# Embedding gather, bilinear field-pair interactions and a three-layer scoring tower

A Trainium2 kernel in raw Bass, and a series of changes to it. Each change is traced through the code, then its result is given.

For each of four batch tiles the GPSIMD engine gathers embedding rows, the Scalar engine duplicates them into `twice`, and the Tensor engine transposes each field into one of three PSUM `x_banks`. The Scalar engine copies a bank to `xt` and to a rounded `x_hi`, the Vector engine writes the remainder to `x_lo`, and the Tensor engine multiplies both by the split pair kernels into two `y_banks`. The Vector engine multiplies each result by `xt` into `prod`, and `ones_strip` matmuls sum the products into `acc`, which the Scalar engine evacuates for the sync engine to store. The Scalar, Vector and Tensor engines walk one list, `ORDER`, in which each picks out its own steps; semaphores, some seeded with one tile's count, order everything between engines. After the last tile the stored sums and the dense inputs run through three matmul layers.

## The inputs

The reference program's inputs, by name, type and shape:

~~~text
dense_ctx: float32 [2048, 16]
ids: int32 [2048, 32]
tbl_0: float32 [1000, 64]
tbl_1: float32 [125000, 64]
tbl_2: float32 [1250, 64]
tbl_3: float32 [12500, 64]
tbl_4: float32 [12500, 64]
tbl_5: float32 [1250, 64]
tbl_6: float32 [1000, 64]
tbl_7: float32 [1000, 64]
tbl_8: float32 [12500, 64]
tbl_9: float32 [12500, 64]
tbl_10: float32 [125000, 64]
tbl_11: float32 [12500, 64]
tbl_12: float32 [125000, 64]
tbl_13: float32 [12500, 64]
tbl_14: float32 [1250, 64]
tbl_15: float32 [1000, 64]
tbl_16: float32 [1250, 64]
tbl_17: float32 [1250, 64]
tbl_18: float32 [12500, 64]
tbl_19: float32 [1000, 64]
tbl_20: float32 [12500, 64]
tbl_21: float32 [1000, 64]
tbl_22: float32 [1000, 64]
tbl_23: float32 [1000, 64]
tbl_24: float32 [1000, 64]
tbl_25: float32 [1000, 64]
tbl_26: float32 [1250, 64]
tbl_27: float32 [1250, 64]
tbl_28: float32 [1000, 64]
tbl_29: float32 [1000, 64]
tbl_30: float32 [1000, 64]
tbl_31: float32 [1000, 64]
W_top1: float32 [544, 512]
b_top1: float32 [512]
W_top2: float32 [512, 256]
b_top2: float32 [256]
W_top3: float32 [256, 1]
L0_rec_kernels: float32 [496, 64, 64]
~~~

## The kernel

This version passes the check below.

~~~python
import concourse.bass as bass
from concourse import mybir
from contextlib import ExitStack, nullcontext
P = 128
BATCH, FIELDS, DIM = 2048, 32, 64
DENSE = 16
N1, N2 = 512, 256
COUPLES = FIELDS // 2
FIELD_QUADS = FIELDS // 4
TILE = 512
TILES = BATCH // TILE
ROWSETS = TILE // P
GATHER_SLOTS = 4
Y_SLOTS = 2
X_BANKS = 3
PROD_SLOTS = 4
QUADS = 4
STACK_SLOTS = 4
UNITS_PER_CHUNK = 64
RAW_CHUNKS = 16
RAW_SLOTS = 4
RAW_PLACE = [3, 2, 1, 0, 3, 2, 1, 0, 2, 1, 0, 2, 1, 0, 1, 0]
def interaction_units():
    units = []
    for quad in range(FIELD_QUADS - 1, -1, -1):
        a, b, c, d = range(4 * quad, 4 * quad + 4)
        above = range(COUPLES - 1, 2 * quad + 1, -1)
        units += [(i, m) for i in (d, c, b) for m in above]
        units += [(b, COUPLES), (c, COUPLES + 1)]
        units += [(a, m) for m in (*above, 2 * quad + 1)]
    for j in range(0, len(units), 2):
        if units[j][1] > units[j + 1][1]:
            units[j], units[j + 1] = units[j + 1], units[j]
    return units
def couple_fields(i, m):
    first = 4 * (i // 4)
    if m == COUPLES:
        return first, first + 3
    if m == COUPLES + 1:
        return first + 1, first + 3
    return 2 * m, 2 * m + 1
UNITS = interaction_units()
PAIRS = FIELDS * (FIELDS - 1) // 2
BLOCKS = 2 * len(UNITS)
CHUNKS = -(-len(UNITS) // UNITS_PER_CHUNK)
RAW_BLOCKS = BLOCKS // RAW_CHUNKS
def last_product(wanted):
    return max(u // 2 for u, unit in enumerate(UNITS) if wanted(*unit))
def last_of_step(i):
    return last_product(lambda a, _: a == i)
def last_of_couple(m):
    return last_product(lambda a, b: b == m or b >= COUPLES and a // 4 == m // 2)
def last_of_quad(quad):
    return last_product(lambda a, b: a // 4 == quad and b >= COUPLES)
def first_of_step(i):
    return min(u for u, unit in enumerate(UNITS) if unit[0] == i) // 2
def stack_slot(f):
    return STACK_SLOTS - 1 if f == 0 else (FIELDS - 2 - f) % STACK_SLOTS
def slot_before(f):
    g = f + 1
    while g % FIELDS == FIELDS - 1 or stack_slot(g % FIELDS) != stack_slot(f):
        g += 1
    return g if g < FIELDS else g - 2 * FIELDS
N_PROD = len(UNITS) // 2
N_GROUPS = N_PROD // 2
GROUPS_PER_CHUNK = UNITS_PER_CHUNK // QUADS
FIELDS_AT = first_of_step(0)
AHEAD = 6
START = [
    *[("split k", r) for r in range(5)],
    ("double", 31), ("double", 30), ("split k", 5), ("copy", 31), ("copy", 30), ("high", 30),
    ("split k", 6), ("low", 30), ("split k", 7), ("double", 29), ("double", 28), ("split k", 8),
    ("copy", 29), ("high", 29), ("copy", 28), ("high", 28), ("low", 29), ("low", 28),
    ("split k", 9), ("extra", 7), ("split k", 10), ("double", 27), ("double", 26), ("split k", 11),
    ("copy", 27), ("copy", 26), ("split k", 12), ("double", 25), ("double", 24), ("split k", 13)]
RAW_STARTED = sum(what[0] == "split k" for what in START)
SHORT_STEPS = 16
assert N_PROD % Y_SLOTS == 0 and N_PROD % PROD_SLOTS == 0 and (FIELDS + 1) % X_BANKS == 0
def plan():
    first = FIELDS - 1 - STACK_SLOTS
    lows, extras = {}, []
    def low_after(j, latest):
        if j < SHORT_STEPS:
            return j
        after = j + 1 + j % 2
        while lows.get(after):
            after += 2
        return max(j, min(after, latest))
    order = [("high", first), ("low", first)]
    group = 0
    for j in range(N_PROD):
        if j == FIELDS_AT:
            order.append(("fields",))
        order.append(("product", j))
        if j % 2 == 0 and j // 2 < RAW_CHUNKS - RAW_STARTED:
            order.append(("split k", RAW_STARTED + j // 2))
        if j == FIELDS_AT + 1:
            order.append(("read fields",))
        for i in range(FIELDS - 2, 0, -1):
            if max(map(last_of_step, range(i, FIELDS - 1))) == j:
                for f in range(first - 1, -1, -1):
                    if slot_before(f) == i:
                        order.append(("high", f))
                        lows.setdefault(low_after(j, first_of_step(f) - 1), []).append(f)
                if i - 5 >= 0:
                    for pending in lows.values():
                        if i - 5 + X_BANKS in pending:
                            pending.remove(i - 5 + X_BANKS)
                            order.append(("low", i - 5 + X_BANKS))
                    order.append(("transpose", i - 5))
                if i == FIELDS - 3:
                    order.append(("extra", FIELD_QUADS - 2))
                elif i % 4 == 3 and i // 4 < FIELD_QUADS - 2:
                    extras.append(("extra", i // 4))
        order += [("low", f) for f in lows.pop(j, ())]
        if j % 2 == 1 and j >= 3:
            order.append(("sum", group))
            group += 1
            order += extras
            extras = []
        for n, step in enumerate((1, 2, 3, 4, 6)):
            if j == FIELDS_AT + step:
                f = 2 * FIELDS - 1 - n
                order.append(("transpose", f))
                if 1 <= n < STACK_SLOTS:
                    order.append(("high", f))
                    lows.setdefault(low_after(j, N_PROD - 1), []).append(f)
                if n == 3:
                    order.append(("extra", 2 * FIELD_QUADS - 1))
    order.append(("transpose", 2 * FIELDS - AHEAD))
    order.append(("sum", group))
    assert not lows
    return order
ORDER = plan()
def z_row(u):
    c, r = divmod(u, UNITS_PER_CHUNK)
    s, q = divmod(r, QUADS)
    return c, 32 * q + 2 * s
def field_row(f):
    s, q = divmod(f // 2, QUADS)
    return 32 * q + 2 * s + f % 2
def ends_chunk(g):
    return g % GROUPS_PER_CHUNK == GROUPS_PER_CHUNK - 1 or g == N_GROUPS - 1
DENSE_ROW = 2 * (COUPLES // QUADS)
EVACS = [*range(CHUNKS - 1), CHUNKS, CHUNKS - 1]
N_EVACS = len(EVACS)
J1, J2 = N1 // P, N2 // P
MLP_STEPS = [(layer, b, j) for layer, n in ((1, J1), (2, J2), (3, 1)) for b in range(2) for j in range(n)]
MLP = len(MLP_STEPS)
MLP_PASSES = TILES // 2
def mlp_at(layer, b, j):
    return MLP_STEPS.index((layer, b, j))
def tower_program(nc, dense_t, ids, tables, pair_k, w1, b1, w2, b2, w3, sums, out):
    f32, f32r, i32 = mybir.dt.float32, mybir.dt.float32r, mybir.dt.int32
    ACT = mybir.ActivationFunctionType
    ALU = mybir.AluOpType
    with ExitStack() as ctx:
        def sb(name, shape, dt):
            return ctx.enter_context(nc.sbuf_tensor(name, shape, dt))
        def bank(name, shape):
            return ctx.enter_context(nc.psum_tensor(name, shape, f32))
        def sem(name):
            return ctx.enter_context(nc.semaphore(name))
        k_split = sb("k_split", [P, BLOCKS, DIM], f32r)
        x_hi = sb("x_hi", [P, STACK_SLOTS, TILE], f32r)
        x_lo = sb("x_lo", [P, STACK_SLOTS, TILE], f32r)
        xt = sb("xt", [P, COUPLES + 2, TILE], f32)
        prod = sb("prod", [P, PROD_SLOTS, 2 * TILE], f32)
        rows = sb("rows", [P, GATHER_SLOTS, ROWSETS, 2, DIM], f32)
        twice = sb("twice", [P, 2, ROWSETS, 2, DIM], f32)
        sums_sb = sb("sums_sb", [P, TILE], f32)
        ids_now = sb("ids_now", [P, ROWSETS * FIELDS], i32)
        ones_strip = sb("ones_strip", [P, 62], f32)
        ident = sb("ident", [P, P], f32)
        b1_sb = sb("b1_sb", [P, J1], f32)
        b2_sb = sb("b2_sb", [P, J2], f32)
        w3_sb = sb("w3_sb", [P, J2], f32)
        xt_flat = xt[:, :, :].rearrange("p m b -> p (m b)")
        raw_cols = RAW_BLOCKS * DIM
        raw = [xt_flat[0:DIM, r * raw_cols:(r + 1) * raw_cols].rearrange("p (k e) -> p k e", e=DIM)
               for r in range(RAW_SLOTS)]
        prod_flat = prod[:, :, :].rearrange("p s b -> p (s b)").rearrange("p (s b) -> p s b", b=TILE)
        rows_flat = rows[:, :, :, :, :].rearrange("p s c h d -> p (s c h d)").rearrange(
            "p (s b) -> p s b", b=TILE)
        w1_sb = xt[:, COUPLES - CHUNKS - 1:COUPLES, :]
        w2_sb = twice[:, :, :, :, :].rearrange("p h c a d -> p (h c a d)").rearrange("p (k n) -> p k n", k=J1)
        h_in_first = COUPLES - 2 * (CHUNKS + 1)
        h_in = [xt[:, h_in_first:h_in_first + CHUNKS + 1, :], prod_flat[:, 0:CHUNKS + 1, :]]
        h1 = [xt[:, J2:J2 + J1, :], rows_flat]
        h2 = [xt[:, 0:J2, :], prod_flat[:, CHUNKS + 1:CHUNKS + 1 + J2, :]]
        y_sb = [prod_flat[0:1, CHUNKS + 1 + J2, :], sums_sb[0:1, :]]
        y_banks = [bank(f"y{i}", [P, 2, TILE]) for i in range(Y_SLOTS)]
        acc = bank("acc", [P, TILE])
        x_banks = [bank(f"x{i}", [P, TILE]) for i in range(X_BANKS)]
        mlp_bank = [y_banks[b // 2][:, b % 2, :] for b in range(2 * Y_SLOTS)] + \
            [x[:] for x in x_banks] + [acc[:]]
        ids_loaded = sem("ids_loaded")
        ident_zeroed = sem("ident_zeroed")
        strip_zeroed = sem("strip_zeroed")
        consts_made = sem("consts_made")
        raw_loaded = [sem(f"raw_loaded{r}") for r in range(RAW_SLOTS)]
        k_high = sem("k_high")
        k_ready = sem("k_ready")
        pool_passed = sem("pool_passed")
        act_passed = sem("act_passed")
        gathered = [sem(f"gathered{s}") for s in range(GATHER_SLOTS)]
        doubled = sem("doubled")
        transposed = sem("transposed")
        xt_copied = sem("xt_copied")
        high_made = sem("high_made")
        extra_made = sem("extra_made")
        x_free = sem("x_free")
        y_full = sem("y_full")
        y_free = sem("y_free")
        summed = sem("summed")
        fields_summed = sem("fields_summed")
        acc_read = sem("acc_read")
        stored = sem("stored")
        small_loaded = sem("small_loaded")
        weights_loaded = sem("weights_loaded")
        h_loaded = [sem(f"h_loaded{b}") for b in range(2)]
        mlp_done = sem("mlp_done")
        mlp_read = sem("mlp_read")
        out_stored = [sem(f"out_stored{b}") for b in range(2)]
        block = ctx.enter_context(nc.Block())
        def before(t, n):
            return (t + 1) * n
        ROWS_IN = COUPLES // GATHER_SLOTS * ROWSETS * 2 * 16
        def raw_slot(r):
            return RAW_PLACE[r], RAW_PLACE[:r].count(RAW_PLACE[r])
        def left(slot):
            return max(r for r in range(RAW_CHUNKS) if RAW_PLACE[r] == slot) + 1
        def nth(f):
            return FIELDS - 1 - f
        X_USES = FIELDS
        def freed(t, f):
            return X_USES * t + nth(f)
        def in_tile(t, f):
            return (t, f) if f < FIELDS else (t + 1, f - FIELDS)
        def guard(engine, t, f):
            return engine.If(t < TILES - 1) if f >= FIELDS else nullcontext()
        @block.gpsimd
        def _(pool):
            pool.memset(ident[:], 0.0).then_inc(ident_zeroed, 1)
            pool.wait_ge(ident_zeroed, 1)
            pool.affine_select(out=ident[:], in_=ident[:], compare_op=ALU.not_equal, fill=1.0, base=0,
                               pattern=[[-1, P]], channel_multiplier=1).then_inc(consts_made, 1)
            with pool.Fori(0, TILES) as t:
                pool.dma_start(ids_now[:], ids[:, bass.ds(t, 1), :].rearrange("p o n -> p (o n)")
                               ).then_inc(ids_loaded, 16)
                pool.wait_ge(ids_loaded, 16 * (t + 1))
                pool.sem_inc(pool_passed, 1)
                for k in range(COUPLES):
                    m, s = COUPLES - 1 - k, k % GATHER_SLOTS
                    pool.wait_ge(doubled, before(t, FIELDS) + 2 * (k - GATHER_SLOTS) + 2)
                    pool.sem_inc(pool_passed, 1)
                    for h in (1, 0):
                        for c in range(ROWSETS):
                            f = 2 * m + h
                            pool.indirect_dma_start(
                                out=rows[:, s, c, h, :], out_offset=None, in_=tables[f],
                                in_offset=bass.IndirectOffsetOnAxis(
                                    ap=ids_now[:, c * FIELDS + f:c * FIELDS + f + 1], axis=0)
                            ).then_inc(gathered[s], 16)
                for s in range(GATHER_SLOTS):
                    pool.wait_ge(gathered[s], before(t, ROWS_IN))
                    pool.sem_inc(pool_passed, 1)
        @block.sync
        def _(sp):
            for r in range(RAW_CHUNKS):
                s, used = raw_slot(r)
                if used:
                    sp.wait_ge(k_ready, max(q for q in range(r) if raw_slot(q)[0] == s) + 1)
                sp.dma_start(raw[s],
                             pair_k[:, r * raw_cols:(r + 1) * raw_cols].rearrange("p (k e) -> p k e", e=DIM)
                             ).then_inc(raw_loaded[s], 16)
            sp.dma_start(b1_sb[:], b1).then_inc(small_loaded, 16)
            sp.dma_start(b2_sb[:], b2).then_inc(small_loaded, 16)
            sp.dma_start(w3_sb[:], w3).then_inc(small_loaded, 16)
            def store_sums(t, n):
                if EVACS[n] == CHUNKS:
                    sp.wait_ge(x_free, X_USES * (t + 1))
                else:
                    sp.wait_ge(acc_read, before(t, CHUNKS) + EVACS[n] + 1)
                sp.dma_start(sums[EVACS[n], :, bass.ds(t * TILE, TILE)], sums_sb[:]).then_inc(stored, 16)
            with sp.Fori(0, TILES - 1) as t:
                for n in range(N_EVACS):
                    store_sums(t, n)
            t = TILES - 1
            for n in range(N_EVACS - 1):
                store_sums(t, n)
            sp.wait_ge(transposed, TILES * FIELDS)
            sp.dma_start(w2_sb, w2).then_inc(weights_loaded, 16)
            sp.wait_ge(y_free, before(t, N_PROD) + last_of_couple(COUPLES - CHUNKS - 1) + 1)
            sp.dma_start(w1_sb, w1).then_inc(weights_loaded, 16)
            def load_h(n, b):
                cols = bass.ds(n * TILE, TILE)
                lo, hi = DENSE_ROW, DENSE_ROW + DENSE
                sp.dma_start(h_in[b][:, 0:CHUNKS, :], sums[0:CHUNKS, :, cols].rearrange("c p b -> p c b")
                             ).then_inc(h_loaded[b], 16)
                sp.dma_start(h_in[b][0:lo, CHUNKS, :], sums[CHUNKS, 0:lo, cols]).then_inc(h_loaded[b], 16)
                sp.dma_start(h_in[b][lo:hi, CHUNKS, :], dense_t[:, cols]).then_inc(h_loaded[b], 16)
                sp.dma_start(h_in[b][hi:P, CHUNKS, :], sums[CHUNKS, hi:P, cols]).then_inc(h_loaded[b], 16)
            sp.wait_ge(y_free, before(t, N_PROD) + last_of_couple(h_in_first) + 1)
            sp.wait_ge(stored, 16 * (N_EVACS + 1))
            load_h(0, 0)
            store_sums(t, N_EVACS - 1)
            sp.wait_ge(summed, before(t, N_GROUPS) + N_GROUPS)
            sp.wait_ge(stored, 16 * (TILES * N_EVACS + 1))
            load_h(1, 1)
            with sp.Fori(1, MLP_PASSES) as i:
                for b in range(2):
                    sp.wait_ge(mlp_done, i * MLP + mlp_at(1, b, J1 - 1) + 1)
                    load_h(2 * i + b, b)
        @block.scalar
        def _(act):
            act.sem_inc(acc_read, CHUNKS)
            act.sem_inc(stored, 16)
            act.sem_inc(doubled, FIELDS)
            act.sem_inc(mlp_read, MLP)
            for b in range(2):
                act.sem_inc(out_stored[b], 16)
            def double(t, f):
                k, s = nth(f) // 2, nth(f) // 2 % GATHER_SLOTS
                act.wait_ge(gathered[s], ROWS_IN * t + (k // GATHER_SLOTS + 1) * (ROWSETS * 32))
                nc.scalar.copy(twice[:, f % 2, :, :, :],
                               rows[:, s, :, f % 2:f % 2 + 1, :].to_broadcast([P, ROWSETS, 2, DIM])
                               ).then_inc(doubled, 1)
            def copy_field(t, f):
                act.wait_ge(transposed, FIELDS * t + nth(f) + 1)
                act.wait_ge(y_free, before(t, N_PROD) - N_PROD + last_of_couple(f // 2) + 1)
                part = slice(DIM * (f % 2), DIM * (f % 2) + DIM)
                nc.scalar.copy(xt[part, f // 2, :], x_banks[nth(f) % X_BANKS][part, :]).then_inc(xt_copied, 1)
            def make_high(t, f):
                g = slot_before(f)
                act.wait_ge(y_full, before(t, N_PROD) + (last_of_step(g) if g >= 0 else
                                                         last_of_step(g + FIELDS) - N_PROD) + 1)
                nc.scalar.copy(x_hi[:, stack_slot(f), :], x_banks[nth(f) % X_BANKS][:]
                               ).then_inc(high_made, 1)
            def make_extra(t, quad):
                last = last_of_quad(quad + 1) if quad < FIELD_QUADS - 1 else last_of_quad(0) - N_PROD
                act.wait_ge(y_free, before(t, N_PROD) + last + 1)
                act.wait_ge(xt_copied, FIELDS * t + nth(4 * quad) + 1)
                nc.scalar.copy(xt[0:DIM, COUPLES, :], xt[0:DIM, 2 * quad, :]).then_inc(extra_made, 1)
                nc.scalar.copy(xt[0:DIM, COUPLES + 1, :], xt[DIM:P, 2 * quad, :]).then_inc(extra_made, 1)
                nc.scalar.copy(xt[DIM:P, COUPLES:COUPLES + 2, :],
                               xt[DIM:P, 2 * quad + 1:2 * quad + 2, :].to_broadcast([DIM, 2, TILE])
                               ).then_inc(extra_made, 1)
            def k_high_part(r):
                s, used = raw_slot(r)
                act.wait_ge(raw_loaded[s], 16 * (used + 1))
                nc.scalar.copy(k_split[0:DIM, r * RAW_BLOCKS:(r + 1) * RAW_BLOCKS, :], raw[s]
                               ).then_inc(k_high, 1)
            for what, n in START:
                if what == "split k":
                    k_high_part(n)
                elif what == "double":
                    double(0, n)
                elif what == "copy":
                    if n == FIELDS - 1:
                        act.wait_ge(k_ready, left(3))
                    copy_field(0, n)
                elif what == "high":
                    make_high(0, n)
                elif what == "extra":
                    make_extra(0, n)
            act.wait_ge(k_ready, left(2))
            with act.Fori(0, TILES) as t:
                for what in ORDER:
                    if what[0] == "transpose":
                        f = what[1]
                        with guard(act, t, f):
                            copy_field(*in_tile(t, f))
                        with guard(act, t, f if f >= 2 else FIELDS):
                            double(*in_tile(t, f - 2 if f >= 2 else f - 2 + 2 * FIELDS))
                    elif what[0] == "split k":
                        with act.If(t < 1):
                            k_high_part(what[1])
                            if what[1] == RAW_CHUNKS - 1:
                                act.wait_ge(k_ready, RAW_CHUNKS)
                                act.sem_inc(act_passed, 1)
                    elif what[0] == "extra":
                        with guard(act, t, 4 * what[1]):
                            make_extra(*((t, what[1]) if what[1] < FIELD_QUADS else
                                         (t + 1, what[1] - FIELD_QUADS)))
                    elif what[0] == "high":
                        with guard(act, t, what[1]):
                            make_high(*in_tile(t, what[1]))
                    elif what[0] == "sum" and ends_chunk(what[1]):
                        act.wait_ge(summed, before(t, N_GROUPS) + what[1] + 1)
                        n = EVACS.index(what[1] // GROUPS_PER_CHUNK)
                        act.wait_ge(stored, 16 * (t * N_EVACS + n + 1))
                        nc.scalar.copy(sums_sb[:], acc[:]).then_inc(acc_read, 1)
            act.wait_ge(y_free, before(TILES - 1, N_PROD) + N_PROD)
            act.wait_ge(summed, before(TILES - 1, N_GROUPS) + N_GROUPS)
            act.wait_ge(stored, 16 * (TILES * N_EVACS + 1))
            act.wait_ge(small_loaded, 48)
            with act.Fori(0, MLP_PASSES) as i:
                for n, (layer, b, j) in enumerate(MLP_STEPS):
                    act.wait_ge(mlp_done, before(i, MLP) + n + 1)
                    src = mlp_bank[n % 8]
                    if layer == 1:
                        nc.scalar.activation(h1[b][:, j, :], src, ACT.Relu, bias=b1_sb[:, j:j + 1]
                                             ).then_inc(mlp_read, 1)
                    elif layer == 2:
                        nc.scalar.activation(h2[b][:, j, :], src, ACT.Relu, bias=b2_sb[:, j:j + 1]
                                             ).then_inc(mlp_read, 1)
                    else:
                        act.wait_ge(out_stored[b], 16 * (i + 1))
                        nc.scalar.copy(y_sb[b], src[0:1, :]).then_inc(mlp_read, 1)
                        act.wait_ge(mlp_read, before(i, MLP) + n + 1)
                        act.dma_start(out[0:1, bass.ds((2 * i + b) * TILE, TILE)], y_sb[b]
                                      ).then_inc(out_stored[b], 16)
            for b in range(2):
                act.wait_ge(out_stored[b], 16 * (MLP_PASSES + 1))
        @block.vector
        def _(dve):
            dve.memset(ones_strip[:], 0.0).then_inc(strip_zeroed, 1)
            dve.wait_ge(strip_zeroed, 1)
            dve.memset(ones_strip[0:DIM, 30:31], 1.0).then_inc(consts_made, 1)
            dve.memset(ones_strip[DIM:P, 31:32], 1.0).then_inc(consts_made, 1)
            dve.sem_inc(y_free, N_PROD)
            def k_low_part(r):
                blocks = slice(r * RAW_BLOCKS, (r + 1) * RAW_BLOCKS)
                dve.wait_ge(k_high, r + 1)
                nc.vector.tensor_tensor(k_split[DIM:P, blocks, :], raw[raw_slot(r)[0]],
                                        k_split[0:DIM, blocks, :], ALU.subtract).then_inc(k_ready, 1)
            def make_low(t, f):
                x = x_banks[nth(f) % X_BANKS]
                dve.wait_ge(xt_copied, FIELDS * t + nth(f) + 1)
                dve.wait_ge(high_made, (FIELDS - 1) * t + nth(f))
                nc.vector.tensor_tensor(x_lo[:, stack_slot(f), :], x[:], x_hi[:, stack_slot(f), :],
                                        ALU.subtract).then_inc(x_free, 1)
            def multiply(t, j):
                dve.wait_ge(y_full, before(t, N_PROD) + j + 1)
                dve.wait_ge(summed, before(t, N_GROUPS) + (j - PROD_SLOTS) // 2 + 1)
                for a, m in UNITS[2 * j:2 * j + 2]:
                    if m >= COUPLES:
                        dve.wait_ge(extra_made, 3 * (FIELD_QUADS * t + FIELD_QUADS - a // 4))
                m0, m1 = UNITS[2 * j][1], UNITS[2 * j + 1][1]
                x = xt[:, m0:m1 + 1:m1 - m0, :] if m1 > m0 else xt[:, m0:m0 + 1, :].to_broadcast([P, 2, TILE])
                nc.vector.tensor_tensor(prod[:, j % PROD_SLOTS, :].rearrange("p (a b) -> p a b", a=2),
                                        y_banks[j % Y_SLOTS][:, :, :], x, ALU.mult).then_inc(y_free, 1)
            def read_fields(t):
                dve.wait_ge(fields_summed, t + 1)
                dve.wait_ge(stored, 16 * (t * N_EVACS + CHUNKS))
                nc.vector.tensor_copy(sums_sb[:], x_banks[FIELDS % X_BANKS][:]).then_inc(x_free, 1)
            for what, n in START:
                if what == "split k":
                    k_low_part(n)
                elif what == "low":
                    make_low(0, n)
            with dve.Fori(0, TILES) as t:
                for what in ORDER:
                    if what[0] == "product":
                        multiply(t, what[1])
                    elif what[0] == "read fields":
                        read_fields(t)
                    elif what[0] == "split k":
                        with dve.If(t < 1):
                            k_low_part(what[1])
                    elif what[0] == "low":
                        with guard(dve, t, what[1]):
                            make_low(*in_tile(t, what[1]))
        @block.tensor
        def _(pe):
            pe.sem_inc(y_full, N_PROD)
            pe.sem_inc(summed, N_GROUPS)
            pe.sem_inc(mlp_done, MLP)
            pe.wait_ge(consts_made, 3)
            def transpose_field(t, f):
                pe.wait_ge(doubled, before(t, FIELDS) + nth(f) + 1)
                if nth(f) == X_BANKS:
                    pe.wait_ge(xt_copied, FIELDS * t + 1)
                elif not isinstance(t, int) or nth(f) > X_BANKS:
                    pe.wait_ge(x_free, X_USES * t + nth(f) - X_BANKS + (nth(f) < X_BANKS))
                for c in range(ROWSETS):
                    last = nc.tensor.transpose(x_banks[nth(f) % X_BANKS][:, P * c:P * c + P],
                                               twice[:, f % 2, c, :, :].rearrange("p a d -> p (a d)"), ident[:])
                last.then_inc(transposed, 1)
            def multiply_units(t, j):
                y = y_banks[j % Y_SLOTS]
                pe.wait_ge(y_free, before(t, N_PROD) + j - Y_SLOTS + 1)
                for a in range(2):
                    u = 2 * j + a
                    i = UNITS[u][0]
                    if j == first_of_step(i):
                        pe.wait_ge(x_free, freed(t, i))
                    if u == 0 or (2 * u + 1) // RAW_BLOCKS > (2 * u - 1) // RAW_BLOCKS:
                        pe.wait_ge(k_ready, (2 * u + 1) // RAW_BLOCKS + 1)
                    k_unit = k_split[:, 2 * u:2 * u + 2, :].rearrange("p a e -> p (a e)")
                    for x, first in ((x_hi, True), (x_lo, False)):
                        last = nc.tensor.matmul(y[:, a, :], k_unit, x[:, stack_slot(i), :],
                                                start=first, stop=not first)
                last.then_inc(y_full, 1)
            def sum_group(t, g):
                c, s = divmod(g, GROUPS_PER_CHUNK)
                if s == 0:
                    pe.wait_ge(acc_read, before(t, CHUNKS) + c)
                pe.wait_ge(y_free, before(t, N_PROD) + 2 * g + 2)
                for q in range(QUADS):
                    last = nc.tensor.matmul(
                        acc[32 * q:32 * q + 32, :], ones_strip[:, 30 - 2 * s:62 - 2 * s],
                        prod[:, (2 * g + q // 2) % PROD_SLOTS, (q % 2) * TILE:(q % 2 + 1) * TILE],
                        start=s == 0, stop=ends_chunk(g))
                last.then_inc(summed, 1)
            def sum_fields(t):
                pe.wait_ge(x_free, freed(t, 0))
                for s in range(COUPLES // QUADS):
                    for q in range(QUADS):
                        last = nc.tensor.matmul(x_banks[FIELDS % X_BANKS][32 * q:32 * q + 32, :],
                                                ones_strip[:, 30 - 2 * s:62 - 2 * s],
                                                xt[:, QUADS * s + q, :],
                                                start=s == 0, stop=s == COUPLES // QUADS - 1)
                last.then_inc(fields_summed, 1)
            for f in range(FIELDS - 1, FIELDS - 1 - AHEAD, -1):
                transpose_field(0, f)
            with pe.Fori(0, TILES) as t:
                for what in ORDER:
                    if what[0] == "transpose":
                        with guard(pe, t, what[1]):
                            transpose_field(*in_tile(t, what[1]))
                    elif what[0] == "product":
                        multiply_units(t, what[1])
                    elif what[0] == "sum":
                        sum_group(t, what[1])
                    elif what[0] == "fields":
                        sum_fields(t)
            pe.wait_ge(y_free, before(TILES - 1, N_PROD) + N_PROD)
            pe.wait_ge(weights_loaded, 32)
            pe.wait_ge(small_loaded, 48)
            with pe.Fori(0, MLP_PASSES) as i:
                for n, (layer, b, j) in enumerate(MLP_STEPS):
                    if layer == 1 and j == 0:
                        pe.wait_ge(h_loaded[b], 64 * (i + 1))
                    elif layer == 2 and j == 0:
                        pe.wait_ge(mlp_read, before(i, MLP) + mlp_at(1, b, J1 - 1) + 1)
                    elif layer == 3:
                        pe.wait_ge(mlp_read, before(i, MLP) + mlp_at(2, b, J2 - 1) + 1)
                    if n == 7:
                        pe.wait_ge(acc_read, before(TILES - 1, CHUNKS) + CHUNKS)
                    held = n - 8 if n >= 8 else max(x for x in range(MLP) if x % 8 == n) - MLP
                    pe.wait_ge(mlp_read, before(i, MLP) + held + 1)
                    w, x, k = ((w1_sb, h_in, CHUNKS + 1), (w2_sb, h1, J1), (None, h2, J2))[layer - 1]
                    dst = mlp_bank[n % 8] if layer < 3 else mlp_bank[n % 8][0:1, :]
                    for c in range(k):
                        lhs = w3_sb[:, c:c + 1] if layer == 3 else w[:, c, j * P:(j + 1) * P]
                        last = nc.tensor.matmul(dst, lhs, x[b][:, c, :], start=c == 0, stop=c == k - 1)
                    last.then_inc(mlp_done, 1)
def kernel(**inputs):
    import numpy as np
    import concourse.bacc as bacc
    from concourse.bass_utils import run_bass_kernel_spmd
    f32 = mybir.dt.float32
    nc = bacc.Bacc("TRN2", target_bir_lowering=False, num_devices=1)
    arrays = {}
    def dram_in(name, a):
        a = np.ascontiguousarray(a)
        arrays[name] = a
        return nc.dram_tensor(name, a.shape, mybir.dt.from_np(a.dtype), kind="ExternalInput").ap()
    ids = np.asarray(inputs["ids"]).reshape(TILES, ROWSETS, P, FIELDS).transpose(2, 0, 1, 3)
    ids = ids.reshape(P, TILES, ROWSETS * FIELDS)
    index = {}
    for i in range(FIELDS):
        for j in range(i + 1, FIELDS):
            index[(i, j)] = len(index)
    pair_k = np.asarray(inputs["L0_rec_kernels"])
    k = np.zeros((DIM, BLOCKS, DIM), pair_k.dtype)
    w_top1 = np.asarray(inputs["W_top1"])
    w1 = np.zeros((CHUNKS + 1, P, N1), w_top1.dtype)
    for u, (i, m) in enumerate(UNITS):
        c, row = z_row(u)
        for h, f in enumerate(couple_fields(i, m)):
            pair = index[(min(i, f), max(i, f))]
            k[:, 2 * u + h] = pair_k[pair] if i < f else pair_k[pair].T
            w1[c, row + h] = w_top1[FIELDS + pair]
    for f in range(FIELDS):
        w1[CHUNKS, field_row(f)] = w_top1[f]
    w1[CHUNKS, DENSE_ROW:DENSE_ROW + DENSE] = w_top1[FIELDS + PAIRS:]
    args = [
        dram_in("dense_t", np.asarray(inputs["dense_ctx"]).T),
        dram_in("ids", ids),
        [dram_in(f"tbl_{f}", np.asarray(inputs[f"tbl_{f}"])) for f in range(FIELDS)],
        dram_in("pair_k", k.reshape(DIM, BLOCKS * DIM)),
        dram_in("w1", w1.transpose(1, 0, 2)),
        dram_in("b1", np.asarray(inputs["b_top1"]).reshape(J1, P).T),
        dram_in("w2", np.asarray(inputs["W_top2"]).reshape(J1, P, N2).transpose(1, 0, 2)),
        dram_in("b2", np.asarray(inputs["b_top2"]).reshape(J2, P).T),
        dram_in("w3", np.asarray(inputs["W_top3"]).reshape(J2, P).T),
        nc.dram_tensor("sums", (CHUNKS + 1, P, BATCH), f32).ap(),
        nc.dram_tensor("out", (1, BATCH), f32, kind="ExternalOutput").ap(),
    ]
    tower_program(nc, *args)
    r = run_bass_kernel_spmd(nc, [arrays], core_ids=[0])
    return r.results[0]["out"].reshape(BATCH, 1)
~~~

## The check

Each version is built for the chip and then run in the instruction-level simulator with its race detector on. The run must end, and the outputs must be finite and agree with the reference within bounds. A version can fail by a data race (a PSUM bank conflict among them), a semaphore race, a deadlock, NaN or inf, wrong values, a read of memory that it has not written, or a refusal by the build. The simulator fills memory that was never written with NaN and refuses most reads of bytes that still belong to an earlier tile.

## Change 1, to the kernel above

~~~diff
--- before.py
+++ after.py
@@ -19,7 +19,8 @@
 UNITS_PER_CHUNK = 64
 RAW_CHUNKS = 16
 RAW_SLOTS = 4
-RAW_PLACE = [3, 2, 1, 0, 3, 2, 1, 0, 2, 1, 0, 2, 1, 0, 1, 0]
+RAW_EARLY = 8
+RAW_LATE_SLOTS = 2
 def interaction_units():
     units = []
     for quad in range(FIELD_QUADS - 1, -1, -1):
@@ -66,36 +67,23 @@
 GROUPS_PER_CHUNK = UNITS_PER_CHUNK // QUADS
 FIELDS_AT = first_of_step(0)
 AHEAD = 6
-START = [
-    *[("split k", r) for r in range(5)],
-    ("double", 31), ("double", 30), ("split k", 5), ("copy", 31), ("copy", 30), ("high", 30),
-    ("split k", 6), ("low", 30), ("split k", 7), ("double", 29), ("double", 28), ("split k", 8),
-    ("copy", 29), ("high", 29), ("copy", 28), ("high", 28), ("low", 29), ("low", 28),
-    ("split k", 9), ("extra", 7), ("split k", 10), ("double", 27), ("double", 26), ("split k", 11),
-    ("copy", 27), ("copy", 26), ("split k", 12), ("double", 25), ("double", 24), ("split k", 13)]
-RAW_STARTED = sum(what[0] == "split k" for what in START)
-SHORT_STEPS = 16
 assert N_PROD % Y_SLOTS == 0 and N_PROD % PROD_SLOTS == 0 and (FIELDS + 1) % X_BANKS == 0
 def plan():
     first = FIELDS - 1 - STACK_SLOTS
-    lows, extras = {}, []
+    lows = {0: [first]}
     def low_after(j, latest):
-        if j < SHORT_STEPS:
-            return j
-        after = j + 1 + j % 2
-        while lows.get(after):
-            after += 2
-        return max(j, min(after, latest))
-    order = [("high", first), ("low", first)]
+        return max(j, min(j + 1 + j % 2, latest))
+    order = [("high", first)]
     group = 0
     for j in range(N_PROD):
         if j == FIELDS_AT:
             order.append(("fields",))
         order.append(("product", j))
-        if j % 2 == 0 and j // 2 < RAW_CHUNKS - RAW_STARTED:
-            order.append(("split k", RAW_STARTED + j // 2))
+        if j % 2 == 0 and j // 2 < RAW_CHUNKS - RAW_EARLY:
+            order.append(("split k", RAW_EARLY + j // 2))
         if j == FIELDS_AT + 1:
             order.append(("read fields",))
+        order += [("low", f) for f in lows.pop(j, ())]
         for i in range(FIELDS - 2, 0, -1):
             if max(map(last_of_step, range(i, FIELDS - 1))) == j:
                 for f in range(first - 1, -1, -1):
@@ -103,21 +91,12 @@
                         order.append(("high", f))
                         lows.setdefault(low_after(j, first_of_step(f) - 1), []).append(f)
                 if i - 5 >= 0:
-                    for pending in lows.values():
-                        if i - 5 + X_BANKS in pending:
-                            pending.remove(i - 5 + X_BANKS)
-                            order.append(("low", i - 5 + X_BANKS))
                     order.append(("transpose", i - 5))
-                if i == FIELDS - 3:
-                    order.append(("extra", FIELD_QUADS - 2))
-                elif i % 4 == 3 and i // 4 < FIELD_QUADS - 2:
-                    extras.append(("extra", i // 4))
-        order += [("low", f) for f in lows.pop(j, ())]
+                if i % 4 == 3:
+                    order.append(("extra", i // 4))
         if j % 2 == 1 and j >= 3:
             order.append(("sum", group))
             group += 1
-            order += extras
-            extras = []
         for n, step in enumerate((1, 2, 3, 4, 6)):
             if j == FIELDS_AT + step:
                 f = 2 * FIELDS - 1 - n
@@ -127,8 +106,8 @@
                     lows.setdefault(low_after(j, N_PROD - 1), []).append(f)
                 if n == 3:
                     order.append(("extra", 2 * FIELD_QUADS - 1))
+    order.append(("sum", group))
     order.append(("transpose", 2 * FIELDS - AHEAD))
-    order.append(("sum", group))
     assert not lows
     return order
 ORDER = plan()
@@ -227,9 +206,10 @@
             return (t + 1) * n
         ROWS_IN = COUPLES // GATHER_SLOTS * ROWSETS * 2 * 16
         def raw_slot(r):
-            return RAW_PLACE[r], RAW_PLACE[:r].count(RAW_PLACE[r])
-        def left(slot):
-            return max(r for r in range(RAW_CHUNKS) if RAW_PLACE[r] == slot) + 1
+            if r < RAW_EARLY:
+                return r % RAW_SLOTS, r // RAW_SLOTS
+            s = (r - RAW_EARLY) % RAW_LATE_SLOTS
+            return s, RAW_EARLY // RAW_SLOTS + (r - RAW_EARLY) // RAW_LATE_SLOTS
         def nth(f):
             return FIELDS - 1 - f
         X_USES = FIELDS
@@ -351,20 +331,18 @@
                 act.wait_ge(raw_loaded[s], 16 * (used + 1))
                 nc.scalar.copy(k_split[0:DIM, r * RAW_BLOCKS:(r + 1) * RAW_BLOCKS, :], raw[s]
                                ).then_inc(k_high, 1)
-            for what, n in START:
-                if what == "split k":
-                    k_high_part(n)
-                elif what == "double":
-                    double(0, n)
-                elif what == "copy":
-                    if n == FIELDS - 1:
-                        act.wait_ge(k_ready, left(3))
-                    copy_field(0, n)
-                elif what == "high":
-                    make_high(0, n)
-                elif what == "extra":
-                    make_extra(0, n)
-            act.wait_ge(k_ready, left(2))
+            for r in range(RAW_EARLY):
+                k_high_part(r)
+            double(0, FIELDS - 1)
+            double(0, FIELDS - 2)
+            act.wait_ge(k_ready, RAW_EARLY)
+            for f in range(FIELDS - 1, FIELDS - 1 - AHEAD, -1):
+                copy_field(0, f)
+                double(0, f - 2)
+                if FIELDS - 1 > f >= FIELDS - STACK_SLOTS:
+                    make_high(0, f)
+                if f == FIELDS - STACK_SLOTS:
+                    make_extra(0, FIELD_QUADS - 1)
             with act.Fori(0, TILES) as t:
                 for what in ORDER:
                     if what[0] == "transpose":
@@ -425,6 +403,8 @@
                 dve.wait_ge(k_high, r + 1)
                 nc.vector.tensor_tensor(k_split[DIM:P, blocks, :], raw[raw_slot(r)[0]],
                                         k_split[0:DIM, blocks, :], ALU.subtract).then_inc(k_ready, 1)
+            for r in range(RAW_EARLY):
+                k_low_part(r)
             def make_low(t, f):
                 x = x_banks[nth(f) % X_BANKS]
                 dve.wait_ge(xt_copied, FIELDS * t + nth(f) + 1)
@@ -445,11 +425,8 @@
                 dve.wait_ge(fields_summed, t + 1)
                 dve.wait_ge(stored, 16 * (t * N_EVACS + CHUNKS))
                 nc.vector.tensor_copy(sums_sb[:], x_banks[FIELDS % X_BANKS][:]).then_inc(x_free, 1)
-            for what, n in START:
-                if what == "split k":
-                    k_low_part(n)
-                elif what == "low":
-                    make_low(0, n)
+            for f in range(FIELDS - 2, FIELDS - 1 - STACK_SLOTS, -1):
+                make_low(0, f)
             with dve.Fori(0, TILES) as t:
                 for what in ORDER:
                     if what[0] == "product":
~~~

The change replaces the interleaved `START` list and `RAW_PLACE` with eight early key splits and later ones through two `raw` slots, and reorders lows, extras and the last sum in `plan`. Two things are to be checked: whether late `raw` loads into `xt` are consumed before `copy_field` writes there, and whether each `make_low` that `transpose_field` awaits through `x_free` precedes any product queued behind that transpose.

Each `raw` slot is 31 × 64 = 1984 columns of `xt`. Chunks 0 to 7 use all four slots, and the Scalar engine waits for `k_ready` 8 before its first `copy_field`. Chunks 8 to 15 use slots 0 and 1, which end at column 3967, inside couple 7. Chunk 15 is split after product 14, where the Scalar engine waits for `k_ready` 16; until then it has copied only fields 16 and above, couples 8 and above. This place holds.

Field 19 has `nth` 12, so its transpose waits for `x_free` 9, the low of field 22. `plan` appends that transpose after product 6, the last of step 24. Field 22 takes the slot of field 26, whose last unit is in product 5, so `low_after(5, 8)` returns 7. Lows 30 to 23 supply only 8.

On the Tensor engine this transpose stands in front of product 7's matmuls. On the Vector engine `multiply` 7, which waits for `y_full` 124 + 8, stands in front of the ninth low. Each waits for the other.

Verdict: it deadlocks.

Result: the version deadlocked.

~~~text
DeadlockException: Deadlock detected!
simulate(): machine quiescent with 13 timeline(s) still parked — deadlock:
  Core 0: PE waits for DVE, DVE waits for PE.
  The program has branches, so an instruction said to be still to come may never run.
  Core 0: PE is stuck at I-2827 (Matmult, kernel.py:455): x_free (Sem121) is 8 and must be >= 9. DVE I-1572 (TensorTensor, kernel.py:412) adds 1 on each pass of its loop, and DVE is stuck in that loop at I-1662; 31 more instructions would add to it.
  Core 0: DVE is stuck at I-1662 (EventSemaphore, just before kernel.py:422): y_full (Sem122) is 131 and must be >= 132. PE I-2700 (Matmult, kernel.py:470) adds 1 on each pass of its loop, and PE is stuck in that loop at I-2827; 123 more instructions would add to it.
[cut]
~~~

## Change 2, to the kernel above

~~~diff
--- before.py
+++ after.py
@@ -19,7 +19,8 @@
 UNITS_PER_CHUNK = 64
 RAW_CHUNKS = 16
 RAW_SLOTS = 4
-RAW_PLACE = [3, 2, 1, 0, 3, 2, 1, 0, 2, 1, 0, 2, 1, 0, 1, 0]
+RAW_EARLY = 8
+RAW_LATE_SLOTS = 2
 def interaction_units():
     units = []
     for quad in range(FIELD_QUADS - 1, -1, -1):
@@ -66,36 +67,23 @@
 GROUPS_PER_CHUNK = UNITS_PER_CHUNK // QUADS
 FIELDS_AT = first_of_step(0)
 AHEAD = 6
-START = [
-    *[("split k", r) for r in range(5)],
-    ("double", 31), ("double", 30), ("split k", 5), ("copy", 31), ("copy", 30), ("high", 30),
-    ("split k", 6), ("low", 30), ("split k", 7), ("double", 29), ("double", 28), ("split k", 8),
-    ("copy", 29), ("high", 29), ("copy", 28), ("high", 28), ("low", 29), ("low", 28),
-    ("split k", 9), ("extra", 7), ("split k", 10), ("double", 27), ("double", 26), ("split k", 11),
-    ("copy", 27), ("copy", 26), ("split k", 12), ("double", 25), ("double", 24), ("split k", 13)]
-RAW_STARTED = sum(what[0] == "split k" for what in START)
-SHORT_STEPS = 16
 assert N_PROD % Y_SLOTS == 0 and N_PROD % PROD_SLOTS == 0 and (FIELDS + 1) % X_BANKS == 0
 def plan():
     first = FIELDS - 1 - STACK_SLOTS
-    lows, extras = {}, []
+    lows = {0: [first]}
     def low_after(j, latest):
-        if j < SHORT_STEPS:
-            return j
-        after = j + 1 + j % 2
-        while lows.get(after):
-            after += 2
-        return max(j, min(after, latest))
-    order = [("high", first), ("low", first)]
+        return max(j, min(j + 1 + j % 2, latest))
+    order = [("high", first)]
     group = 0
     for j in range(N_PROD):
         if j == FIELDS_AT:
             order.append(("fields",))
         order.append(("product", j))
-        if j % 2 == 0 and j // 2 < RAW_CHUNKS - RAW_STARTED:
-            order.append(("split k", RAW_STARTED + j // 2))
+        if j % 2 == 0 and j // 2 < RAW_CHUNKS - RAW_EARLY:
+            order.append(("split k", RAW_EARLY + j // 2))
         if j == FIELDS_AT + 1:
             order.append(("read fields",))
+        order += [("low", f) for f in lows.pop(j, ())]
         for i in range(FIELDS - 2, 0, -1):
             if max(map(last_of_step, range(i, FIELDS - 1))) == j:
                 for f in range(first - 1, -1, -1):
@@ -108,16 +96,11 @@
                             pending.remove(i - 5 + X_BANKS)
                             order.append(("low", i - 5 + X_BANKS))
                     order.append(("transpose", i - 5))
-                if i == FIELDS - 3:
-                    order.append(("extra", FIELD_QUADS - 2))
-                elif i % 4 == 3 and i // 4 < FIELD_QUADS - 2:
-                    extras.append(("extra", i // 4))
-        order += [("low", f) for f in lows.pop(j, ())]
+                if i % 4 == 3:
+                    order.append(("extra", i // 4))
         if j % 2 == 1 and j >= 3:
             order.append(("sum", group))
             group += 1
-            order += extras
-            extras = []
         for n, step in enumerate((1, 2, 3, 4, 6)):
             if j == FIELDS_AT + step:
                 f = 2 * FIELDS - 1 - n
@@ -127,8 +110,8 @@
                     lows.setdefault(low_after(j, N_PROD - 1), []).append(f)
                 if n == 3:
                     order.append(("extra", 2 * FIELD_QUADS - 1))
+    order.append(("sum", group))
     order.append(("transpose", 2 * FIELDS - AHEAD))
-    order.append(("sum", group))
     assert not lows
     return order
 ORDER = plan()
@@ -227,9 +210,10 @@
             return (t + 1) * n
         ROWS_IN = COUPLES // GATHER_SLOTS * ROWSETS * 2 * 16
         def raw_slot(r):
-            return RAW_PLACE[r], RAW_PLACE[:r].count(RAW_PLACE[r])
-        def left(slot):
-            return max(r for r in range(RAW_CHUNKS) if RAW_PLACE[r] == slot) + 1
+            if r < RAW_EARLY:
+                return r % RAW_SLOTS, r // RAW_SLOTS
+            s = (r - RAW_EARLY) % RAW_LATE_SLOTS
+            return s, RAW_EARLY // RAW_SLOTS + (r - RAW_EARLY) // RAW_LATE_SLOTS
         def nth(f):
             return FIELDS - 1 - f
         X_USES = FIELDS
@@ -351,20 +335,18 @@
                 act.wait_ge(raw_loaded[s], 16 * (used + 1))
                 nc.scalar.copy(k_split[0:DIM, r * RAW_BLOCKS:(r + 1) * RAW_BLOCKS, :], raw[s]
                                ).then_inc(k_high, 1)
-            for what, n in START:
-                if what == "split k":
-                    k_high_part(n)
-                elif what == "double":
-                    double(0, n)
-                elif what == "copy":
-                    if n == FIELDS - 1:
-                        act.wait_ge(k_ready, left(3))
-                    copy_field(0, n)
-                elif what == "high":
-                    make_high(0, n)
-                elif what == "extra":
-                    make_extra(0, n)
-            act.wait_ge(k_ready, left(2))
+            for r in range(RAW_EARLY):
+                k_high_part(r)
+            double(0, FIELDS - 1)
+            double(0, FIELDS - 2)
+            act.wait_ge(k_ready, RAW_EARLY)
+            for f in range(FIELDS - 1, FIELDS - 1 - AHEAD, -1):
+                copy_field(0, f)
+                double(0, f - 2)
+                if FIELDS - 1 > f >= FIELDS - STACK_SLOTS:
+                    make_high(0, f)
+                if f == FIELDS - STACK_SLOTS:
+                    make_extra(0, FIELD_QUADS - 1)
             with act.Fori(0, TILES) as t:
                 for what in ORDER:
                     if what[0] == "transpose":
@@ -425,6 +407,8 @@
                 dve.wait_ge(k_high, r + 1)
                 nc.vector.tensor_tensor(k_split[DIM:P, blocks, :], raw[raw_slot(r)[0]],
                                         k_split[0:DIM, blocks, :], ALU.subtract).then_inc(k_ready, 1)
+            for r in range(RAW_EARLY):
+                k_low_part(r)
             def make_low(t, f):
                 x = x_banks[nth(f) % X_BANKS]
                 dve.wait_ge(xt_copied, FIELDS * t + nth(f) + 1)
@@ -445,11 +429,8 @@
                 dve.wait_ge(fields_summed, t + 1)
                 dve.wait_ge(stored, 16 * (t * N_EVACS + CHUNKS))
                 nc.vector.tensor_copy(sums_sb[:], x_banks[FIELDS % X_BANKS][:]).then_inc(x_free, 1)
-            for what, n in START:
-                if what == "split k":
-                    k_low_part(n)
-                elif what == "low":
-                    make_low(0, n)
+            for f in range(FIELDS - 2, FIELDS - 1 - STACK_SLOTS, -1):
+                make_low(0, f)
             with dve.Fori(0, TILES) as t:
                 for what in ORDER:
                     if what[0] == "product":
~~~

The change replaces the `START` list and `RAW_PLACE` with a fixed prologue of eight key splits, and moves lows and extras in `plan` while keeping the early `pending` lows. Two things are to be checked: whether each `make_low` that `transpose_field` awaits through `x_free` can run without a product queued behind that transpose, and whether `copy_field` writes `xt` only where `raw` chunks have been consumed.

A transpose with `nth` above 3 waits for `x_free` `nth` − 3 within its tile, which is the low of field f + 3. `plan` appends transpose f at step i = f + 5 and, for f up to 23, high f + 3 at step f + 7, never later, because the running maximum cannot fall as i descends. The `pending` loop then places low f + 3, if it is still waiting, directly in front of the transpose: field 19's, after product 6, pulls forward low 22, due after 7. Transposes 25 and 24 find low 28 in the prologue and low 27 after product 0. For the next tile, 63 and 62 need lows 1 and 0, after products 89 and 103; 61 needs `read fields`, after 117; 59 and 58 need lows 62 and 61, after 119 and 121, and stand behind product 122 and at the end.

Slots 2 and 3 hold only chunks below 8, and the Scalar engine waits for `k_ready` 8 before any `copy_field`. Later chunks stay below column 3968. Chunk 15's split, after product 14, waits for `k_ready` 16; field 14, the first to write those bytes, is transposed after product 19.

Verdict: it passes the check.

Result: the version passed the check.

## Change 3, on top of change 2

~~~diff
--- before.py
+++ after.py
@@ -368,7 +368,7 @@
                     elif what[0] == "high":
                         with guard(act, t, what[1]):
                             make_high(*in_tile(t, what[1]))
-                    elif what[0] == "sum" and ends_chunk(what[1]):
+                    elif what[0] == "sum" and what[1] % GROUPS_PER_CHUNK == GROUPS_PER_CHUNK - 1:
                         act.wait_ge(summed, before(t, N_GROUPS) + what[1] + 1)
                         n = EVACS.index(what[1] // GROUPS_PER_CHUNK)
                         act.wait_ge(stored, 16 * (t * N_EVACS + n + 1))
@@ -412,8 +412,8 @@
             def make_low(t, f):
                 x = x_banks[nth(f) % X_BANKS]
                 dve.wait_ge(xt_copied, FIELDS * t + nth(f) + 1)
-                dve.wait_ge(high_made, (FIELDS - 1) * t + nth(f))
-                nc.vector.tensor_tensor(x_lo[:, stack_slot(f), :], x[:], x_hi[:, stack_slot(f), :],
+                dve.wait_ge(high_made, FIELDS * t + nth(f) + 1)
+                nc.vector.tensor_tensor(x_lo[:, f % STACK_SLOTS, :], x[:], x_hi[:, f % STACK_SLOTS, :],
                                         ALU.subtract).then_inc(x_free, 1)
             def multiply(t, j):
                 dve.wait_ge(y_full, before(t, N_PROD) + j + 1)
~~~

The change narrows the condition under which the Scalar engine copies `acc` to `sums_sb`, and gives `make_low` a new `high_made` threshold and the slot index `f % STACK_SLOTS`. Two things are to be checked: whether `acc_read` still reaches every count awaited for the last chunk, and whether `make_low` waits for a reachable `high_made` count and uses the slot `make_high` and `multiply_units` use.

The Scalar engine seeds `acc_read` with 4 and adds one per copy of `acc`. Group 61 closes chunk 3, but 61 % 16 is 13, so a tile now adds 3. The second tile's first `sum_group` waits for 8 and can find only 7. That circle lies behind the first tile's products.

The Vector engine's first low is `make_low(0, 30)`, whose threshold is now 0 + 1 + 1 = 2, met by the highs of fields 30 and 29. `make_high` writes `x_hi` at `stack_slot(f)`: slot 0 for 30, 1 for 29, 2 for 28. The low reads slot 30 % 4 = 2.

`make_high(0, 28)` stands behind `copy_field(0, 28)` and `double(0, 26)`, and the Trainium skill's page "PSUM — Partial Sum Buffer" states that the Scalar queue is strict FIFO. The Vector engine has finished its eight `k_low_part` calls, since the Scalar engine waited for `k_ready` 8, so it starts when the count reaches 2. It reads a slot that nothing has written, before any product, and hence before the `acc_read` fault can be met.

Verdict: it reads memory that it has not written, or goes out of bounds.

Result: the version read memory that it had not written, or went out of bounds.

~~~text
RuntimeError: Attempt to read data for sbuf tensor x_hi (id: 7) accessed memory that's uninitialized
~~~

## Change 4, to the kernel above

~~~diff
--- before.py
+++ after.py
@@ -52,6 +52,10 @@
     return last_product(lambda a, b: b == m or b >= COUPLES and a // 4 == m // 2)
 def last_of_quad(quad):
     return last_product(lambda a, b: a // 4 == quad and b >= COUPLES)
+def first_of_quad(quad):
+    return min(u for u, (a, b) in enumerate(UNITS) if a // 4 == quad and b >= COUPLES) // 2
+def last_of_steps(i):
+    return max(map(last_of_step, range(i, FIELDS - 1)))
 def first_of_step(i):
     return min(u for u, unit in enumerate(UNITS) if unit[0] == i) // 2
 def stack_slot(f):
@@ -66,6 +70,7 @@
 GROUPS_PER_CHUNK = UNITS_PER_CHUNK // QUADS
 FIELDS_AT = first_of_step(0)
 AHEAD = 6
+LEAD = 4
 START = [
     *[("split k", r) for r in range(5)],
     ("double", 31), ("double", 30), ("split k", 5), ("copy", 31), ("copy", 30), ("high", 30),
@@ -78,6 +83,12 @@
 assert N_PROD % Y_SLOTS == 0 and N_PROD % PROD_SLOTS == 0 and (FIELDS + 1) % X_BANKS == 0
 def plan():
     first = FIELDS - 1 - STACK_SLOTS
+    transpose_at, high_at = {}, {}
+    for f in range(first - 1, -1, -1):
+        if f < FIELDS - AHEAD:
+            wanted_at = first_of_quad(f // 4) if f % 4 == 0 else first_of_step(f)
+            transpose_at[f] = max(last_of_steps(f + 5), wanted_at - LEAD, transpose_at.get(f + 1, 0))
+        high_at[f] = max(last_of_steps(slot_before(f)), transpose_at.get(f, 0), high_at.get(f + 1, 0))
     lows, extras = {}, []
     def low_after(j, latest):
         if j < SHORT_STEPS:
@@ -96,22 +107,21 @@
             order.append(("split k", RAW_STARTED + j // 2))
         if j == FIELDS_AT + 1:
             order.append(("read fields",))
-        for i in range(FIELDS - 2, 0, -1):
-            if max(map(last_of_step, range(i, FIELDS - 1))) == j:
-                for f in range(first - 1, -1, -1):
-                    if slot_before(f) == i:
-                        order.append(("high", f))
-                        lows.setdefault(low_after(j, first_of_step(f) - 1), []).append(f)
-                if i - 5 >= 0:
-                    for pending in lows.values():
-                        if i - 5 + X_BANKS in pending:
-                            pending.remove(i - 5 + X_BANKS)
-                            order.append(("low", i - 5 + X_BANKS))
-                    order.append(("transpose", i - 5))
-                if i == FIELDS - 3:
+        for f in range(first, -1, -1):
+            if transpose_at.get(f) == j:
+                for pending in lows.values():
+                    if f + X_BANKS in pending:
+                        pending.remove(f + X_BANKS)
+                        order.append(("low", f + X_BANKS))
+                order.append(("transpose", f))
+                if f == 4 * (FIELD_QUADS - 2):
                     order.append(("extra", FIELD_QUADS - 2))
-                elif i % 4 == 3 and i // 4 < FIELD_QUADS - 2:
-                    extras.append(("extra", i // 4))
+            if high_at.get(f) == j:
+                order.append(("high", f))
+                lows.setdefault(low_after(j, first_of_step(f) - 1), []).append(f)
+        for quad in range(FIELD_QUADS - 2):
+            if max(last_of_step(4 * quad + 3), transpose_at[4 * quad]) == j:
+                extras.append(("extra", quad))
         order += [("low", f) for f in lows.pop(j, ())]
         if j % 2 == 1 and j >= 3:
             order.append(("sum", group))
~~~

The change schedules the transpose of each field from 25 down at most `LEAD` products ahead of its first use, no earlier than before, and places highs and extras from the resulting tables. Two things are to be checked: whether every `make_low` that `transpose_field` awaits through `x_free` precedes that transpose in `ORDER`, and whether `make_extra` and `make_low` still precede, on their engines, the products that need their results.

Transposes 25 and 24 follow product 0; 23, 22, 21, 20 and 19 follow 3, 5, 7, 9 and 12, and so on to field 0 after 111, at least two products apart from field 23 on. Each high from 23 down shares its transpose's product, and its low follows within two products. Transpose f waits for low f + 3: 24 finds 27 at the head of `ORDER`, 23 and 22 find 26 and 25 after product 0, 21 finds 24 after 1, 14 (after 30) finds 17 after 19, and 0 finds 3 after 91. Next-tile transposes 63 and 62, after 117 and 118, need lows 1 and 0, after 105 and 113; 59 and 58 need 62 and 61, after 119 and 121.

Extra 6 follows product 0, and product 4 needs it. Extras 5 to 0 follow 9, 21, 39, 59, 83 and 111, while the first products needing them are 13, 25, 42, 62, 87 and 115. Their own `y_free` waits name products 5, 13, 26, 42, 63 and 87, all earlier. Lows whose highs follow product 16 or later are capped at `first_of_step(f) - 1`, and earlier ones follow their high's own product: field 0's follows 113, and product 116 needs it.

Verdict: it passes the check.

Result: the version passed the check.

## Change 5, on top of change 4

~~~diff
--- before.py
+++ after.py
@@ -81,13 +81,14 @@
 RAW_STARTED = sum(what[0] == "split k" for what in START)
 SHORT_STEPS = 16
 assert N_PROD % Y_SLOTS == 0 and N_PROD % PROD_SLOTS == 0 and (FIELDS + 1) % X_BANKS == 0
-def plan():
+def plan(first_tile):
     first = FIELDS - 1 - STACK_SLOTS
     transpose_at, high_at = {}, {}
     for f in range(first - 1, -1, -1):
         if f < FIELDS - AHEAD:
             wanted_at = first_of_quad(f // 4) if f % 4 == 0 else first_of_step(f)
-            transpose_at[f] = max(last_of_steps(f + 5), wanted_at - LEAD, transpose_at.get(f + 1, 0))
+            transpose_at[f] = max(last_of_steps(f + 5), transpose_at.get(f + 1, 0),
+                                  wanted_at - LEAD if first_tile else 0)
         high_at[f] = max(last_of_steps(slot_before(f)), transpose_at.get(f, 0), high_at.get(f + 1, 0))
     lows, extras = {}, []
     def low_after(j, latest):
@@ -103,7 +104,7 @@
         if j == FIELDS_AT:
             order.append(("fields",))
         order.append(("product", j))
-        if j % 2 == 0 and j // 2 < RAW_CHUNKS - RAW_STARTED:
+        if first_tile and j % 2 == 0 and j // 2 < RAW_CHUNKS - RAW_STARTED:
             order.append(("split k", RAW_STARTED + j // 2))
         if j == FIELDS_AT + 1:
             order.append(("read fields",))
@@ -141,7 +142,7 @@
     order.append(("sum", group))
     assert not lows
     return order
-ORDER = plan()
+FIRST_ORDER, ORDER = plan(True), plan(False)
 def z_row(u):
     c, r = divmod(u, UNITS_PER_CHUNK)
     s, q = divmod(r, QUADS)
@@ -248,7 +249,7 @@
         def in_tile(t, f):
             return (t, f) if f < FIELDS else (t + 1, f - FIELDS)
         def guard(engine, t, f):
-            return engine.If(t < TILES - 1) if f >= FIELDS else nullcontext()
+            return engine.If(t < TILES - 1) if f >= FIELDS and not isinstance(t, int) else nullcontext()
         @block.gpsimd
         def _(pool):
             pool.memset(ident[:], 0.0).then_inc(ident_zeroed, 1)
@@ -375,8 +376,8 @@
                 elif what == "extra":
                     make_extra(0, n)
             act.wait_ge(k_ready, left(2))
-            with act.Fori(0, TILES) as t:
-                for what in ORDER:
+            def tile(t, order):
+                for what in order:
                     if what[0] == "transpose":
                         f = what[1]
                         with guard(act, t, f):
@@ -384,11 +385,10 @@
                         with guard(act, t, f if f >= 2 else FIELDS):
                             double(*in_tile(t, f - 2 if f >= 2 else f - 2 + 2 * FIELDS))
                     elif what[0] == "split k":
-                        with act.If(t < 1):
-                            k_high_part(what[1])
-                            if what[1] == RAW_CHUNKS - 1:
-                                act.wait_ge(k_ready, RAW_CHUNKS)
-                                act.sem_inc(act_passed, 1)
+                        k_high_part(what[1])
+                        if what[1] == RAW_CHUNKS - 1:
+                            act.wait_ge(k_ready, RAW_CHUNKS)
+                            act.sem_inc(act_passed, 1)
                     elif what[0] == "extra":
                         with guard(act, t, 4 * what[1]):
                             make_extra(*((t, what[1]) if what[1] < FIELD_QUADS else
@@ -401,6 +401,9 @@
                         n = EVACS.index(what[1] // GROUPS_PER_CHUNK)
                         act.wait_ge(stored, 16 * (t * N_EVACS + n + 1))
                         nc.scalar.copy(sums_sb[:], acc[:]).then_inc(acc_read, 1)
+            tile(0, FIRST_ORDER)
+            with act.Fori(1, TILES) as t:
+                tile(t, ORDER)
             act.wait_ge(y_free, before(TILES - 1, N_PROD) + N_PROD)
             act.wait_ge(summed, before(TILES - 1, N_GROUPS) + N_GROUPS)
             act.wait_ge(stored, 16 * (TILES * N_EVACS + 1))
@@ -460,18 +463,20 @@
                     k_low_part(n)
                 elif what == "low":
                     make_low(0, n)
-            with dve.Fori(0, TILES) as t:
-                for what in ORDER:
+            def tile(t, order):
+                for what in order:
                     if what[0] == "product":
                         multiply(t, what[1])
                     elif what[0] == "read fields":
                         read_fields(t)
                     elif what[0] == "split k":
-                        with dve.If(t < 1):
-                            k_low_part(what[1])
+                        k_low_part(what[1])
                     elif what[0] == "low":
                         with guard(dve, t, what[1]):
                             make_low(*in_tile(t, what[1]))
+            tile(0, FIRST_ORDER)
+            with dve.Fori(1, TILES) as t:
+                tile(t, ORDER)
         @block.tensor
         def _(pe):
             pe.sem_inc(y_full, N_PROD)
@@ -482,7 +487,7 @@
                 pe.wait_ge(doubled, before(t, FIELDS) + nth(f) + 1)
                 if nth(f) == X_BANKS:
                     pe.wait_ge(xt_copied, FIELDS * t + 1)
-                elif not isinstance(t, int) or nth(f) > X_BANKS:
+                elif not isinstance(t, int) or t > 0 or nth(f) > X_BANKS:
                     pe.wait_ge(x_free, X_USES * t + nth(f) - X_BANKS + (nth(f) < X_BANKS))
                 for c in range(ROWSETS):
                     last = nc.tensor.transpose(x_banks[nth(f) % X_BANKS][:, P * c:P * c + P],
@@ -525,8 +530,8 @@
                 last.then_inc(fields_summed, 1)
             for f in range(FIELDS - 1, FIELDS - 1 - AHEAD, -1):
                 transpose_field(0, f)
-            with pe.Fori(0, TILES) as t:
-                for what in ORDER:
+            def tile(t, order):
+                for what in order:
                     if what[0] == "transpose":
                         with guard(pe, t, what[1]):
                             transpose_field(*in_tile(t, what[1]))
@@ -536,6 +541,9 @@
                         sum_group(t, what[1])
                     elif what[0] == "fields":
                         sum_fields(t)
+            tile(0, FIRST_ORDER)
+            with pe.Fori(1, TILES) as t:
+                tile(t, ORDER)
             pe.wait_ge(y_free, before(TILES - 1, N_PROD) + N_PROD)
             pe.wait_ge(weights_loaded, 32)
             pe.wait_ge(small_loaded, 48)
~~~

The change takes the first tile out of the loops on the Scalar, Vector and Tensor engines, gives it `FIRST_ORDER`, and runs the remaining tiles from an `ORDER` without key splits or delayed transposes. Two things are to be checked: whether waits computed from an integer `t`, notably `x_free` in `transpose_field`, keep their thresholds, and whether `FIRST_ORDER` leaves the semaphore counts and buffers that `ORDER` expects.

`tile(0, FIRST_ORDER)` passes the integer 0, so `in_tile(0, 63)` gives (1, 31). In `transpose_field` the added `t > 0` sends fields 31, 30 and 29 of tile 1 to the `x_free` wait, with thresholds 30, 31 and 32: the lows of fields 1 and 0 and then `read_fields`, the last readers of banks 0, 1 and 2. Field 28 waits for `xt_copied` 33. The prologue calls keep t = 0 and skip the wait on banks not yet used. `guard` returns `nullcontext()` for an integer, which is right because 0 is below `TILES - 1`.

Both lists share their tail: transposes 63 to 58, highs and lows 62 to 60, and extra 15. After tile 0 `x_free` has 3 + 28 + 1 + 3 = 35, `high_made` 34 and `xt_copied` 38, which is one tile's 32, 31 and 32 plus 3, 3 and 6. Chunks 14 and 15 are split only in `FIRST_ORDER`, with a wait for `k_ready` 16. In `ORDER`, transposes move earlier yet keep their lows in front: 19 follows product 6 and low 22 follows 5; 3 follows 68 and low 6 follows 65.

Verdict: it passes the check.

Result: the version passed the check.
